# A change to a kernel

A Trainium2 kernel in raw Bass. Each change is traced through the code before it is run; then its result is given, and at the end why.

## The inputs

From the reference program:

~~~python
kernel_name = 'mk_seq_preln_d1_jaxref_r8_11cc29'
~~~

The reference program's inputs, by name, type and shape:

~~~text
L0_attn_x: float32 [4, 256, 512]
L0_attn_in_proj_w: float32 [18560, 512]
L0_attn_conv_w: float32 [10240, 1, 4]
L0_attn_conv_b: float32 [10240]
L0_attn_dt_bias: float32 [128]
L0_attn_A_log: float32 [128]
L0_attn_D: float32 [128]
L0_attn_norm_w: float32 [8192]
L0_attn_out_proj_w: float32 [512, 8192]
L0_ffn_w1: float32 [1792, 512]
L0_ffn_w1_scale: float32 [14, 4]
L0_ffn_w3: float32 [1792, 512]
L0_ffn_w3_scale: float32 [14, 4]
L0_ffn_w2: float32 [512, 1792]
L0_ffn_w2_scale: float32 [4, 14]
~~~

## The kernel

This version passes the check below. Parts that the changes do not touch are left out, as marked.

~~~python
from contextlib import ExitStack
import concourse.bass as bass
from concourse import mybir
F32 = mybir.dt.float32
F32R = mybir.dt.float32r
BF16 = mybir.dt.bfloat16
ALU = mybir.AluOpType
ACT = mybir.ActivationFunctionType
AX = mybir.AxisListType.X
P = 128
B, S, HID = 4, 256, 512
H, HD, N, G, K = 128, 64, 128, 8, 4
INTER = H * HD
TOK = B * S
HALF = TOK // 2
TT = TOK // P
KD = HID // P
TILES = INTER // P
TPG = TILES // G
PAR = K + 3
FF = 1792
FC = 256
NFC = FF // FC
# ... lines 24 to 31 stand in the diff
    def at(self, g, j, n):
        return g * (TPG * self.step + self.win) + j * self.step + (self.start + n)
    def window(self, g, n):
        return g * (TPG * self.step + self.win) + (TPG * self.step + self.start + n)
def over_tiles(eng, step, window):
    with eng.Fori(0, G - 1) as g:
        with eng.Fori(0, TPG // 2) as p:
# ... lines 39 to 41 left out
    with eng.Fori(0, TPG // 2 - 1) as p:
        step(G - 1, 2 * p, 0, True, True)
        step(G - 1, 2 * p + 1, 1, True, True)
    step(G - 1, TPG - 2, 0, True, False)
    step(G - 1, TPG - 1, 1, False, False)
    window(G - 1, False)
def over_chunks(eng, chunk):
    with eng.Fori(0, NFC // 2) as p:
        chunk(2 * p, 0, True)
        chunk(2 * p + 1, 1, True)
# ... lines 52 to 58 stand in the diff
        def sem(name):
            return ctx.enter_context(nc.semaphore(name))
        xhi = sb("xhi", [P, KD, TOK], F32R)
        xlo = sb("xlo", [P, KD, TOK], F32R)
        gated = sb("gated", [P, TPG, TOK])
        resid = sb("resid", [P, TT, HID])
        wo_hi = sb("wo_hi", [P, TPG, HID], F32R)
        wo_lo = sb("wo_lo", [P, TPG, HID], F32R)
        wo_raw = sb("wo_raw", [P, HID])
        w_raw = sb("w_raw", [P, 2, HID])
        w_hi = sb("w_hi", [P, 2, 2, HID], F32R)
        w_lo = sb("w_lo", [P, 2, 2, HID], F32R)
        g_hi = sb("g_hi", [P, 2, 4, P], F32R)
        g_lo = sb("g_lo", [P, 2, 4, P], F32R)
        v = sb("v", [P, 2, HALF])
        hs = sb("hs", [P, 2, TOK])
        gate = sb("gate", [P, 2, TOK])
        xdt = sb("xdt", [P, TT, P])
# ... lines 77 to 84 stand in the diff
        dt = sb("dt", [P, TT, H])
        ident = sb("ident", [P, P])
        upto = sb("upto", [P, P])
        ones = sb("ones", [P, 1])
        par_sb = sb("par_sb", [P, TILES, PAR])
        parbc_sb = sb("parbc_sb", [P, G, 2, K + 1])
        stats = sb("stats", [P, 2, 6])
        mv = sb("mv", [P, TT, 2])
        rstd = sb("rstd", [P, TT])
        minus_half = sb("minus_half", [P, TT])
        rg = sb("rg", [P, TT])
        qs = sb("qs", [P, 2, 4])
        qr = sb("qr", [P, 2, 4])
        flat = gated[:, :, :].rearrange("p a f -> p (a f)")
        xn = flat[:, 0:2 * HID].rearrange("p (a f) -> p a f", a=2)
        pre = [flat[:, i * TOK:(i + 1) * TOK] for i in range(TPG)]
        dtv, dte, dtu, dtl, dtq, dta = pre[1:7]
# ... lines 102 to 111 stand in the diff
        s1_sb, s3_sb, s2_sb = [xdt[:, i, 0:NFC * 8].rearrange("p (c n k) -> p c n k", c=NFC, n=2) for i in range(3)]
        six = [wo_hi[:, 2 * i:2 * i + 2, :].rearrange("p a f -> p (a f)") for i in range(4)] + \
              [wo_lo[:, 2 * i:2 * i + 2, :].rearrange("p a f -> p (a f)") for i in range(4)] + \
              [w_hi[:, i, :, :].rearrange("p a f -> p (a f)") for i in range(2)] + \
              [w_lo[:, i, :, :].rearrange("p a f -> p (a f)") for i in range(2)]
# ... lines 117 to 120 left out
        def bank(name):
            return ctx.enter_context(nc.psum_tensor(name, [P, HALF], F32))
        proj = [bank("proj0"), bank("proj1")]
        diff = [bank("diff0"), bank("diff1")]
        ybank = [bank("y0"), bank("y1")]
# ... lines 126 to 132 stand in the diff
        s_wdt = sem("wdt_loaded")
        s_ffs = sem("ffn_scales_loaded")
        s_const = sem("consts_made")
        s_wdt_split = sem("wdt_split")
# ... lines 137 to 153 left out
        s_dta = sem("dt_times_a")
        s_cum = sem("cumulative_sums")
        s_cumread = sem("cumulative_sums_read")
        s_part = [sem(f"exact_part{k}") for k in range(3)]
# ... lines 158 to 164 stand in the diff
        ready = Tally(sem("proj_ready"), 8, 4, 4)
        taken = Tally(sem("proj_taken"), 8, 4, 4)
        tap = Tally(sem("tap_done"), 6, 2, 4)
        convs = Tally(sem("conv_inner"), 12, 4, 8)
        tanh = Tally(sem("tanh_done"), 8, 4, 4)
        silu = Tally(sem("silu_done"), 6, 2, 4)
        turned = Tally(sem("hs_transposed"), 0, 2)
        xdts = Tally(sem("xdt_done"), 1, 2)
# ... lines 173 to 181 stand in the diff
        woraw = Tally(sem("wo_raw_loaded"), 0, 16)
        woscaled = Tally(sem("wo_scaled"), 0, 1)
        wohi = Tally(sem("wo_upper"), 0, 1)
        wolo = Tally(sem("wo_lower"), 1, 1)
        varr = Tally(sem("var_ready"), 0, 0, 1)
        rdone = Tally(sem("rms_done"), 0, 0, 2)
        rroot = Tally(sem("rms_root"), 0, 0, 1)
        zeroed = Tally(sem("squares_zeroed"), 1, 0, 1)
        ghi = Tally(sem("g_upper"), 1, 0, 16)
        glo = Tally(sem("g_lower"), 2, 0, 16)
        gused = Tally(sem("g_used"), 2, 0, 16)
        oadded = Tally(sem("out_added"), 2, 0, TT)
        cbr = Tally(sem("cb_ready"), 1, 0, 1)
        cbd = Tally(sem("cb_done"), 3, 0, 3)
# ... lines 196 to 210 left out
        def halves(t, h):
            return t[:, h * HALF:(h + 1) * HALF]
# ... lines 213 to 215 left out
        def _(sp):
            for t in range(TT):
                sp.dma_start(resid[:, t, :], x[t * P:(t + 1) * P, :]).then_inc(s_x[t], 16)
                if t == 1:
                    sp.dma_start(wdt_raw, wdt).then_inc(s_wdt, 16)
                    sp.dma_start(bias_bc, dt_bias.partition_broadcast(P)).then_inc(s_par, 16)
                    sp.dma_start(nega_bc, a_log.partition_broadcast(P)).then_inc(s_par, 16)
            sp.dma_start(par_sb[:, :, :], par).then_inc(s_par, 16)
            sp.dma_start(parbc_sb[:, :, :, :], parbc).then_inc(s_par, 16)
            def load_pair(n, before):
                for i in range(2):
                    if before is not None:
                        sp.wait_ge(split.sem, before + (i - 1))
# ... lines 229 to 260 stand in the diff
            over_tiles(sp, step, window)
            sp.wait_ge(yready.sem, yready.window(G - 1, 0))
            sp.wait_ge(mdone.sem, mdone.window(G - 1, 0))
            def load_ffn(c, first):
                for w, src in enumerate((w1, w3, w2)):
                    if not first:
                        sp.wait_ge(f_hid, 3 * c + w - 2)
                        sp.wait_ge(f_lod, 3 * c + w - 2)
                    sp.dma_start(f_raw[w], src[c, :, :]).then_inc(f_ld[w], 16)
            sp.dma_start(s1_sb[:, :, :, :], s1.partition_broadcast(P)).then_inc(s_ffs, 16)
            sp.dma_start(s3_sb[:, :, :, :], s3.partition_broadcast(P)).then_inc(s_ffs, 16)
            sp.dma_start(s2_sb[:, :, :, :], s2.partition_broadcast(P)).then_inc(s_ffs, 16)
            load_ffn(0, True)
            with sp.Fori(1, NFC) as c:
                load_ffn(c, False)
            for t in range(TT):
                sp.wait_ge(f_acc, TT * (NFC - 1) + t + 3)
                sp.dma_start(out[t * P:(t + 1) * P, :], resid[:, t, :]).then_inc(s_out, 16)
            sp.wait_ge(s_out, 16 * TT)
        @block.gpsimd
        def _(pool):
            e = nc.gpsimd
            pool.sem_inc(gdone.sem, 2)
            pool.sem_inc(sacc.sem, 2)
            pool.sem_inc(glo.sem, 2)
            pool.sem_inc(wolo.sem, 1)
            e.memset(ident[:, :], 0.0).then_inc(s_const, 1)
            e.memset(upto[:, :], 1.0).then_inc(s_const, 1)
            e.memset(after, 1.0).then_inc(s_const, 1)
            e.memset(minus_half[:, :], -0.5).then_inc(s_const, 1)
            pool.wait_ge(s_const, 4)
            e.affine_select(out=ident[:, :], in_=ident[:, :], compare_op=ALU.not_equal, fill=1.0,
                            base=0, pattern=[[-1, P]], channel_multiplier=1).then_inc(s_const, 1)
            e.affine_select(out=upto[:, :], in_=upto[:, :], compare_op=ALU.is_ge, fill=0.0,
                            base=0, pattern=[[1, P]], channel_multiplier=-1).then_inc(s_const, 1)
            e.affine_select(out=after, in_=after, compare_op=ALU.is_gt, fill=0.0,
                            base=0, pattern=[[-1, P]], channel_multiplier=1).then_inc(s_const, 1)
            def roots(n, at, first, count):
                pool.wait_ge(n["var"], at)
                cols = slice(first, first + count)
# ... lines 301 to 315 stand in the diff
            e.tensor_tensor(wo_lo[:, 0, :], wdt_raw, wo_hi[:, 0, :].bitcast(F32), ALU.subtract)\
                .then_inc(s_wdt_split, 1)
            def split_piece(slot, i, parts):
                pool.wait_ge(upper.sem, parts + (i + 1))
                e.tensor_tensor(w_lo[:, slot, i, :], w_raw[:, i, :],
                                w_hi[:, slot, i, :].bitcast(F32), ALU.subtract).then_inc(split.sem, 1)
            def split_pair(slot, parts):
                for i in range(2):
# ... lines 324 to 337 stand in the diff
                    split_pair(par_, split.at(g, j, 0))
                pool.wait_ge(wohi.sem, wohi.at(g, j, 1))
                e.tensor_tensor(wo_lo[:, bass.ds(j, 1), :].rearrange("p a f -> p (a f)"), wo_raw[:, :],
                                wo_hi[:, bass.ds(j, 1), :].rearrange("p a f -> p (a f)").bitcast(F32),
                                ALU.subtract).then_inc(wolo.sem, 1)
# ... lines 343 to 349 stand in the diff
                                    gate[:, par_:par_ + 1, h * HALF:(h + 1) * HALF], ALU.mult)\
                        .then_inc(gdone.sem, 1)
                for h in range(2 if nxt else 0):
                    pool.wait_ge(gdone.sem, gdone.at(g, j, h + 1))
                    pool.wait_ge(sacc.sem, sacc.at(g, j, h - 1))
                    pool.sem_inc(s_held_p)
                    one = gated[:, bass.ds(j, 1), h * HALF:(h + 1) * HALF]
                    e.tensor_tensor(sq[:, h:h + 1, :], one, one, ALU.mult).then_inc(sqs.sem, 1)
                pool.wait_ge(zeroed.sem, zeroed.at(g, 0, 0))
                for h in range(2):
                    pool.wait_ge(sqs.sem, sqs.at(g, j, h + 1))
                    pool.wait_ge(sacc.sem, sacc.at(g, j, h - 1))
                    e.tensor_tensor(halves(sqacc, h), halves(sqacc, h), sq[:, h, :], ALU.add)\
                        .then_inc(sacc.sem, 1)
            def window(g, nxt):
                def lower(i):
# ... lines 366 to 370 left out
                    e.tensor_tensor(g_lo[:, kk, :, :], gated[:, 4 * kk:4 * kk + 4, t * P:(t + 1) * P],
                                    g_hi[:, kk, :, :].bitcast(F32), ALU.subtract).then_inc(glo.sem, 1)
# ... lines 373 to 391 left out
            def dequantise(c, w):
                sc = (s1_sb, s3_sb, s2_sb)[w]
                pool.wait_ge(f_ld[w], 16 * c + 16)
                if w < 2:
                    raw = f_raw[w].rearrange("p (k n f) -> p n k f", k=KD, n=2)
                    scale = sc[:, bass.ds(c, 1), :, :].rearrange("p a n k -> p (a n) k")
                else:
                    raw = f_raw[w].rearrange("p (k n f) -> p k n f", k=2, n=4)
                    scale = sc[:, bass.ds(c, 1), :, :].rearrange("p a k n -> p (a k) n")
                shape = list(raw.shape)
                e.tensor_tensor(raw, raw, scale.unsqueeze(3).broadcast_to(shape), ALU.mult).then_inc(f_deq, 1)
            def ffn_lower(c, par_, w):
                pool.wait_ge(f_hid, 3 * c + w + 1)
                e.tensor_tensor(f_lo[par_][w], f_raw[w], f_hi[par_][w].bitcast(F32),
                                ALU.subtract).then_inc(f_lod, 1)
# ... lines 407 to 415 left out
        def _(act):
            e = nc.scalar
            act.sem_inc(ghi.sem, 1)
# ... lines 419 to 422 left out
            def upper_pair(slot, n):
                for i in range(2):
                    act.wait_ge(s_raw[i], 16 * n + 16)
                    e.copy(w_hi[:, slot, i, :], w_raw[:, i, :]).then_inc(upper.sem, 1)
            act.wait_ge(s_wdt, 16)
            e.copy(wo_hi[:, 0, :], wdt_raw).then_inc(s_wdt_split, 1)
# ... lines 429 to 433 left out
            e.activation(nega_bc, nega_bc, ACT.Exp).then_inc(s_expa, 1)
            for h in range(2):
                act.wait_ge(s_dtp, h + 1)
                e.copy(halves(dt_heads, h), ybank[h][:, :]).then_inc(s_dtc, 1)
            def tap3(h, weights, nready, vfree, banks=proj):
# ... lines 439 to 442 left out
                act.sem_inc(s_held_a)
                e.activation(v[:, h, :], banks[h][:, :], ACT.Identity, bias=weights(K), scale=weights(K - 1))\
                    .then_inc(tap.sem, 1)
# ... lines 446 to 452 left out
            def gate_tanh(dst, h, nready):
                act.wait_ge(ready.sem, nready)
                e.activation(halves(dst, h), proj[h][:, :], ACT.Tanh, scale=0.5).then_inc(tanh.sem, 1)
# ... lines 456 to 459 left out
            e.activation(dte, dtv, ACT.Abs).then_inc(s_abs, 1)
            act.wait_ge(s_abs, 1)
            e.activation(dtq, dte, ACT.Tanh, scale=0.5).then_inc(s_th, 1)
            act.wait_ge(s_th, 1)
            e.activation(dte, dte, ACT.Exp, scale=-1.0).then_inc(s_exp, 1)
# ... lines 465 to 475 left out
                    hs_tanh(bc[:, i, :], h, k0 + 2 * i + h + 1)
            w = bc_weights(0, 0)
            tap3(0, w, 5, 1, bc_banks[0][0])
            tap3(1, w, 6, 2, bc_banks[0][0])
# ... lines 480 to 534 stand in the diff
                act.wait_ge(woraw.sem, woraw.at(g, j, 16))
                act.wait_ge(gused.sem, gused.at(g, 0, 0))
                e.activation(wo_raw[:, :], wo_raw[:, :], ACT.Copy,
                             scale=par_sb[:, bass.ds(TPG * g + j, 1), K + 2:K + 3].rearrange("p a b -> p (a b)"))\
# ... lines 539 to 542 left out
                e.copy(wo_hi[:, bass.ds(j, 1), :].rearrange("p a f -> p (a f)"), wo_raw[:, :])\
                    .then_inc(wohi.sem, 1)
                if not nxt:
                    for h in range(2):
                        act.wait_ge(gdone.sem, gdone.at(g, j, h + 1))
                        act.wait_ge(sacc.sem, sacc.at(g, j, h - 1))
                        e.activation(sq[:, h:h + 1, :], gated[:, bass.ds(j, 1), h * HALF:(h + 1) * HALF],
                                     ACT.Square).then_inc(sqs.sem, 1)
            def window(g, nxt):
                def g_upper(i):
# ... lines 553 to 557 left out
                    e.copy(g_hi[:, kk, :, :], gated[:, 4 * kk:4 * kk + 4, t * P:(t + 1) * P]).then_inc(ghi.sem, 1)
                if nxt:
                    act.wait_ge(yready.sem, yready.window(g, 0))
# ... lines 561 to 577 left out
            def weights_upper(c, par_, w):
                act.wait_ge(f_deq, 3 * c + w + 1)
                e.copy(f_hi[par_][w], f_raw[w]).then_inc(f_hid, 1)
# ... lines 581 to 584 left out
            def tanh_half(c, t):
                act.wait_ge(f_gu, TT * c + t + 1)
                act.wait_ge(f_guf, TT * c + t + 1)
                e.activation(fh[:, t % 2, :], proj[t % 2][:, 0:FC], ACT.Tanh, scale=0.5).then_inc(f_th, 1)
# ... lines 589 to 607 left out
        def _(pe):
# ... lines 609 to 614 left out
            pe.sem_inc(yready.sem, 1)
            pe.sem_inc(gused.sem, 2)
            pe.sem_inc(f_tr, 2)
            pe.sem_inc(f_y, 2)
            def turn_x(n, t, src):
# ... lines 620 to 622 left out
                for k in range(KD):
                    mm = e.transpose(xbank[t % 4][:, k * P:(k + 1) * P], src[:, k * P:(k + 1) * P], ident[:, :])
                mm.then_inc(n["turned"], 1)
            pe.wait_ge(s_const, 7)
# ... lines 627 to 629 left out
            for h in range(2):
                pe.wait_ge(n1["lower"], TT // 2 * (h + 1))
                for k in range(KD):
                    mm = three(ybank[h][:, :], wo_hi[:, 0, k * P:(k + 1) * P], wo_lo[:, 0, k * P:(k + 1) * P],
                               xhi[:, k, h * HALF:(h + 1) * HALF], xlo[:, k, h * HALF:(h + 1) * HALF],
                               k == 0, k == KD - 1)
                mm.then_inc(s_dtp, 1)
            def project(slot, piece, h, nsplit, nfree, banks=proj):
# ... lines 638 to 640 left out
                for k in range(KD):
                    mm = three(banks[h][:, :], w_hi[:, slot, piece, k * P:(k + 1) * P],
# ... lines 643 to 645 left out
                mm.then_inc(ready.sem, 1)
# ... lines 647 to 651 left out
            dt_turned = (trb, misc)
            for h in range(2):
                pe.wait_ge(s_dtc, h + 1)
                for c in range(TT // 2):
                    first = h * HALF + c * P
                    mm = e.transpose(dt_turned[h][:, c * P:(c + 1) * P], dt_heads[:, first:first + P], ident[:, :])
                mm.then_inc(s_dtt, 1)
            for n in range(1, CUM_AFTER + 1):
                first_unit(n)
            pe.wait_ge(s_dta, 1)
            for c in range(TT):
# ... lines 663 to 672 stand in the diff
                pe.wait_ge(silu.sem, nsilu)
                for b in range(B):
                    first, second = 2 * b * P, (2 * b + 1) * P
                    cols = slice(b * P, (b + 1) * P)
                    e.matmul(diff[0][:, cols], bc[:, 0, first:first + P], bc[:, 1, first:first + P], start=True, stop=True)
# ... lines 678 to 684 stand in the diff
                def turn(h):
                    pe.wait_ge(silu.sem, silu.at(g, j, h - 1) if par_ else silu.at(g, j, 0))
                    pe.wait_ge(xdts.sem, xdts.at(g, j, h))
                    for c in range(4):
                        mm = e.transpose(trb[:, c * P:(c + 1) * P],
# ... lines 690 to 745 stand in the diff
                        if n == 2:
                            pe.wait_ge(mdone.sem, mdone.window(g, 0))
                        project(1, n // 2, n % 2, split.window(g, n // 2 - 1), taken.window(g, min(n - 1, 0)),
                                bc_banks[1][n // 2])
                pe.wait_ge(s_const, 14)
                pe.wait_ge(sacc.sem, sacc.window(g, 0))
                for t in range(TT):
                    mm = e.matmul(misc[:, t:t + 1], sqacc[:, t * P:(t + 1) * P], ones[:, :], start=True, stop=True)
                mm.then_inc(varr.sem, 1)
                pe.wait_ge(wolo.sem, wolo.window(g, 0))
                pe.wait_ge(ysum.sem, ysum.window(g, 0))
                for i in range(16):
# ... lines 758 to 761 left out
                    for k in range(4):
                        first, last = kk == 0 and k == 0, kk == 1 and k == 3
# ... lines 764 to 767 left out
                        mm = e.matmul(o, g_lo[:, kk, k, :], wo_hi[:, kt, :], start=False, stop=last)
                    mm.then_inc(gused.sem, 1)
# ... lines 770 to 779 left out
            def gate_up(c, par_, t):
                pe.wait_ge(f_lod, 3 * c + 2)
                pe.wait_ge(f_guf, TT * c + t + 1)
                for w in range(2):
                    for k in range(KD):
                        mm = three(proj[t % 2][:, w * FC:(w + 1) * FC],
# ... lines 786 to 788 left out
                mm.then_inc(f_gu, 1)
            gate_up(0, 0, 0)
            def chunk(c, par_, nxt):
                def down(t):
# ... lines 793 to 795 left out
                    for k in range(2):
                        mm = three(ybank[t % 2][:, :], ht_hi[:, t % 2, k, :], ht_lo[:, t % 2, k, :],
                                   f_hi[par_][2][:, k * HID:(k + 1) * HID], f_lo[par_][2][:, k * HID:(k + 1) * HID],
                                   k == 0, k == 1)
                    mm.then_inc(f_y, 1)
                for t in range(TT):
# ... lines 802 to 809 left out
                    for k in range(2):
                        mm = e.transpose(diff[t % 2][:, k * P:(k + 1) * P], fh[:, 2 + t % 2, k * P:(k + 1) * P], ident[:, :])
                    mm.then_inc(f_tr, 1)
# ... lines 813 to 815 left out
        def _(dve):
            e = nc.vector
            links = [0]
            def link(ins):
# ... lines 820 to 828 stand in the diff
            dve.sem_inc(f_acc, 2)
            def moments(t):
                link(e.bn_stats(stats[:, t % 2, :], resid[:, t, :]))
                e.bn_aggr(mv[:, t, :], stats[:, t % 2, :]).then_inc(s_mv, 1)
            def variances(n, nmv, first, count):
                dve.wait_ge(s_mv, nmv)
                cols = slice(first, first + count)
                e.tensor_scalar(rstd[:, cols], mv[:, cols, 1:2].rearrange("p t a -> p (t a)"), EPS, None, ALU.add)\
                    .then_inc(n["var"], 1)
            def normalise(dst, t):
                return e.tensor_scalar(dst, resid[:, t, :], mv[:, t, 0:1], rstd[:, t:t + 1],
                                       ALU.subtract, ALU.mult)
            def x_lower(n, t):
                dve.wait_ge(n["upper"], t + 1)
                cols = slice(t * P, (t + 1) * P)
                e.tensor_tensor(xlo[:, :, cols], xbank[t % 4][:, :].rearrange("p (k f) -> p k f", k=KD),
                                xhi[:, :, cols].bitcast(F32), ALU.subtract).then_inc(n["lower"], 1)
# ... lines 846 to 861 left out
            e.tensor_scalar(par_sb[:, :, 0:K + 1], par_sb[:, :, 0:K + 1], 0.5, None, ALU.mult).then_inc(s_halved, 1)
            e.tensor_scalar(parbc_sb[:, :, :, :], parbc_sb[:, :, :, :], 0.5, None, ALU.mult).then_inc(s_halved, 1)
            def conv_rest(h, weights, ntap, nconv, between=(), banks=proj):
                dve.wait_ge(tap.sem, ntap)
                dst, src = per_batch(v[:, h, :]), per_batch(banks[h][:, :])
                for d in range(1, K):
                    if d > 1:
                        dve.wait_ge(convs.sem, nconv + (d - 1))
                    e.scalar_tensor_tensor(dst[:, :, d:S], src[:, :, 0:S - d], weights(K - 1 - d),
                                           dst[:, :, d:S], ALU.mult, ALU.add)\
                        .then_inc(taken.sem if d == K - 1 else convs.sem, 1)
                    if d <= len(between):
                        between[d - 1]()
# ... lines 875 to 895 left out
            for h in range(2):
                dve.wait_ge(s_dtt, h + 1)
                e.tensor_tensor(halves(dtv, h).rearrange("p (t f) -> p t f", t=4),
                                dt_turned[h][:, :].rearrange("p (t f) -> p t f", t=4),
                                bias_bc.unsqueeze(1).broadcast_to([P, 4, H]), ALU.add).then_inc(s_dtv, 1)
            conv_rest(1, w, 2, 2)
            dve.wait_ge(s_exp, 1)
            e.tensor_scalar(dtu, dte, 1.0, None, ALU.add).then_inc(s_u, 1)
# ... lines 904 to 907 left out
            link(e.scalar_tensor_tensor(dte, dtu, -1.0, dte, ALU.add, ALU.subtract))
            link(e.scalar_tensor_tensor(dtq, dtq, 1.0, dte, ALU.add, ALU.mult))
            dve.wait_ge(s_ln, 1)
            link(e.scalar_tensor_tensor(dtq, dtq, -0.5, dtl, ALU.mult, ALU.add))
            link(e.scalar_tensor_tensor(dtq, dtv, 0.0, dtq, ALU.max, ALU.add))
            dt_flat = dt[:, :, :].rearrange("p t f -> p (t f)")
            link(e.tensor_scalar(dt_flat, dtq, 100.0, 0.0, ALU.min, ALU.max))
            dve.wait_ge(s_expa, 1)
            e.scalar_tensor_tensor(dta.rearrange("p (t f) -> p t f", t=TT), dt[:, :, :], -1.0,
                                   nega_bc.unsqueeze(1).broadcast_to([P, TT, H]), ALU.mult, ALU.mult)\
                .then_inc(s_dta, 1)
# ... lines 919 to 924 stand in the diff
                for kind, src in enumerate((diff[0], diff[1], misc)):
                    if kind == 1:
                        ins = e.tensor_copy(cb[:, kind, :], src[:, :])
                    else:
                        ins = e.tensor_tensor(cb[:, kind, :].rearrange("p (b f) -> p b f", b=B),
                                              src[:, :].rearrange("p (b f) -> p b f", b=B), mask, ALU.mult)
                    ins.then_inc(cbd.sem, 1)
            cbs_kept(1)
            def step(g, j, par_, nxt, nxt2):
                t = TPG * g + j
                y = hs[:, par_, :]
                def times_dt(h):
# ... lines 937 to 942 stand in the diff
                    e.tensor_tensor(dst, src, scale, ALU.mult).then_inc(xdts.sem, 1)
                def weigh(q):
# ... lines 945 to 978 stand in the diff
                        bc_tile(g + 1, i, tap.window(g, 0), convs.window(g, 0), tanh.window(g, 0),
                                bc_banks[1][i])
                dve.wait_ge(varr.sem, varr.window(g, 1))
                e.tensor_scalar(rg[:, :], misc[:, 0:TT], 1.0 / (4 * TPG * P), EPS, ALU.mult, ALU.add)\
# ... lines 983 to 985 left out
                e.tensor_scalar(rg[:, :], rg[:, :], 0.5, None, ALU.mult).then_inc(rdone.sem, 1)
                dve.wait_ge(rdone.sem, rdone.window(g, 2))
                for t in range(TT):
                    dve.wait_ge(gused.sem, gused.window(g, 2 * t + 2))
                    dve.wait_ge(oadded.sem, oadded.window(g, t - 1))
                    e.scalar_tensor_tensor(resid[:, t, :], ybank[t % 2][:, :], rg[:, t:t + 1], resid[:, t, :],
                                           ALU.mult, ALU.add).then_inc(oadded.sem, 1)
# ... lines 993 to 1015 left out
            def quantise(t, buf, blocks, link):
# ... lines 1017 to 1021 left out
                scale = q.unsqueeze(2).broadcast_to([P, blocks, QB])
# ... lines 1023 to 1044 left out
            def chunk(c, par_, nxt):
                def h_lower(t):
                    dve.wait_ge(f_hth, TT * c + t + 1)
                    e.tensor_tensor(ht_lo[:, t % 2, :, :], diff[t % 2][:, 0:FC].rearrange("p (a f) -> p a f", a=2),
                                    ht_hi[:, t % 2, :, :].bitcast(F32), ALU.subtract).then_inc(f_htl, 1)
                def add_y(t):
                    dve.wait_ge(f_y, TT * c + t + 3)
                    dve.wait_ge(f_acc, TT * c + t + 2)
                    e.tensor_tensor(resid[:, t, :], resid[:, t, :], ybank[t % 2][:, :], ALU.add).then_inc(f_acc, 1)
# ... lines 1054 to 1104 left out
~~~

## The check

Each version is built for the chip and then run in the instruction-level simulator with its race detector on. The run must end, and the outputs must be finite and agree with the reference within bounds. A version can fail by a data race, a semaphore race, a deadlock, NaN or inf, wrong values, a read of memory that it has not written, or a refusal by the build. The simulator fills memory that was never written with NaN and refuses most reads of bytes that still belong to an earlier tile. The race detector takes semaphore waits and drains, with what follows from them, as order. Queue order serves between TensorE's matmuls and transposes, except in the row-tile case below; on another engine it does not order a compute instruction's write after an earlier compute instruction's read, whatever the distance. It also counts as data races, when nothing orders them, two engines on one PSUM bank and 32-partition quadrant, reads included; two matmuls from different row tiles of one tiling mode into one bank and quadrant; and two Pool instructions in which different Q7 cores both read or both write the same 16 partitions, the cores being counted from each operand's start partition. A wait on an engine's compute instruction covers its earlier compute instructions. Most reads of SBUF or PSUM bytes last written under another tensor's name are refused, padding included.

## Change 1, to the kernel above

~~~diff
--- before.py
+++ after.py
@@ -24,8 +24,7 @@
 QB = 128
 FP8_MAX = 448.0
 EPS = 1e-5
-UNITS = 6
-SLOT = [0, 1, 2, 3, 0, 1]
+UNITS = 4
 class Tally:
     def __init__(self, sem, start, step, window=0):
         self.sem, self.start, self.step, self.win = sem, start, step, window
@@ -52,7 +51,7 @@
     chunk(NFC - 1, 0, False)
 def mamba_ffn(nc, x, win, wdt, par, parbc, dt_bias, a_log, wout, w1, w3, w2, s1, s3, s2, out):
     rows_r = nc.dram_tensor("rows_r", (3, H, TOK), BF16, kind="Internal").ap()
-    rows_l = nc.dram_tensor("rows_l", (3, B, H, 3, P), BF16, kind="Internal").ap()
+    grown = nc.dram_tensor("grown", (H, HALF), F32, kind="Internal").ap()
     with ExitStack() as ctx:
         def sb(name, shape, dt=F32):
             return ctx.enter_context(nc.sbuf_tensor(name, shape, dt))
@@ -77,8 +76,11 @@
         M = sb("M", [P, 4, HALF])
         bc = M[:, :, :].rearrange("p (a u) f -> p a (u f)", a=2)
         cb = sb("cb", [P, 3, HALF])
-        row_r = sb("row_r", [P, 2, 2, TOK], BF16)
-        row_l = sb("row_l", [P, 2, 2, 3 * P], BF16)
+        row_r = sb("row_r", [P, 2, TOK], BF16)
+        row_l = sb("row_l", [P, 2, 2 * P], BF16)
+        dt_rest = sb("dt_rest", [P, B, H])
+        xrest = sb("xrest", [P, B, P])
+        decayed = sb("decayed", [P, HALF])
         sq = sb("sq", [P, 2, HALF])
         after, bias_bc, nega_bc = [sq[:, 0, i * P:(i + 1) * P] for i in range(3)]
         sqacc = sb("sqacc", [P, TOK])
@@ -102,10 +104,8 @@
         wdt_raw = pre[7][:, 0:HID]
         dt_heads = xdt[:, :, :].rearrange("p t f -> p (t f)")
         acum, rem = dtv, dtu
-        rev, revrem = dte[:, 0:HALF], dte[:, HALF:TOK]
+        grow = dte[:, 0:HALF]
         r_part = flat[:, 4 * TOK:6 * TOK].bitcast(BF16)[:, 0:3 * TOK].rearrange("p (k f) -> p k f", k=3)
-        neg_part = flat[:, 6 * TOK:8 * TOK].bitcast(BF16)[:, 0:3 * TOK].rearrange("p (k f) -> p k f", k=3)
-        rev_part = pre[0].bitcast(BF16)[:, 0:3 * HALF].rearrange("p (k f) -> p k f", k=3)
         f_raw = [M[:, 0:2, :].rearrange("p a f -> p (a f)"), M[:, 2:4, :].rearrange("p a f -> p (a f)"),
                  cb[:, 0:2, :].rearrange("p a f -> p (a f)")]
         fh = flat[:, 3 * TOK:4 * TOK].rearrange("p (a f) -> p a f", a=4)
@@ -126,7 +126,6 @@
         trb = bank("trb")
         misc = bank("misc")
         xbank = proj + diff
-        dbank = diff + [misc]
         bc_banks = ((diff, proj), (proj, diff))
         s_x = [sem(f"x{t}_loaded") for t in range(TT)]
         s_par = sem("params_loaded")
@@ -158,7 +157,9 @@
         s_rest = sem("rest_of_parts")
         s_rows = sem("rows_stored")
         s_raw = [sem("w_raw0_loaded"), sem("w_raw1_loaded")]
-        s_rowq = [sem("rows_even_loaded"), sem("rows_odd_loaded")]
+        s_rowq = sem("rows_loaded")
+        s_grown = sem("decayed_loaded")
+        s_rest_dt = sem("dt_rest_made")
         s_out = sem("out_stored")
         split = Tally(sem("w_split"), 6, 2, 2)
         upper = Tally(sem("w_upper"), 6, 2, 2)
@@ -173,9 +174,10 @@
         dready = Tally(sem("diff_ready"), 0, UNITS)
         dbound = Tally(sem("diff_bounded"), 0, 4)
         edone = Tally(sem("exp_done"), 0, UNITS)
-        mdone = Tally(sem("decay_done"), 3, UNITS)
+        mdone = Tally(sem("decay_done"), 2, UNITS)
+        scaled = Tally(sem("past_scaled"), 0, 1)
         yready = Tally(sem("y_ready"), 1, 3)
-        ysum = Tally(sem("y_summed"), 2, 2)
+        ysum = Tally(sem("y_summed"), 3, 3)
         gdone = Tally(sem("gated_done"), 2, 2)
         sqs = Tally(sem("squares_done"), 0, 2)
         sacc = Tally(sem("squares_added"), 2, 2)
@@ -229,32 +231,36 @@
                     sp.dma_start(w_raw[:, i, :], win[n, i, :, :]).then_inc(s_raw[i], 16)
             for n in range(3):
                 load_pair(n, 2 * n if n else None)
-            def load_rows(t, par_):
-                sp.dma_start(row_r[0:3, par_, :, :], rows_r[:, bass.ds(2 * t, 2), :]).then_inc(s_rowq[par_], 16)
+            def load_rows(t):
+                sp.dma_start(row_r[0:3, :, :], rows_r[:, bass.ds(2 * t, 2), :]).then_inc(s_rowq, 16)
                 for k in range(3):
-                    sp.dma_start(row_l[3 + 4 * k:7 + 4 * k, par_, :, :].rearrange("b h f -> b (h f)"),
-                                 rows_l[k, :, bass.ds(2 * t, 2), :, :].rearrange("b h q f -> b (h q f)"))\
-                        .then_inc(s_rowq[par_], 16)
+                    sp.dma_start(row_l[3 + 4 * k:7 + 4 * k, :, :],
+                                 rows_r[k, bass.ds(2 * t, 2), :].rearrange("h (b f) -> b h f", b=B)).then_inc(s_rowq, 16)
+            def load_decayed(t):
+                for head in range(2):
+                    sp.dma_start(decayed[head * HD:(head + 1) * HD, :],
+                                 grown[bass.ds(2 * t + head, 1), :].rearrange("a f -> (a f)").partition_broadcast(HD))\
+                        .then_inc(s_grown, 16)
+            sp.wait_ge(s_cumread, 3)
+            sp.dma_start(grown, grow).then_inc(s_rows, 16)
             for k in range(3):
-                sp.wait_ge(s_part[k], 3)
+                sp.wait_ge(s_part[k], 1)
                 sp.dma_start(rows_r[k, :, :], r_part[:, k, :]).then_inc(s_rows, 16)
-                sp.dma_start(rows_l[k, :, :, 1, :].rearrange("b h l -> h b l"),
-                             rev_part[:, k, :].rearrange("h (b l) -> h b l", b=B)).then_inc(s_rows, 16)
-                for z in range(2):
-                    sp.dma_start(rows_l[k, :, :, 2 * z, :].rearrange("b h l -> h b l"),
-                                 neg_part[:, k, :].rearrange("h (b z l) -> h z b l", z=2, b=B)[:, z, :, :])\
-                        .then_inc(s_rows, 16)
-            sp.wait_ge(s_rows, 16 * 12)
+            sp.wait_ge(s_rows, 16 * 4)
             sp.wait_ge(s_const, 13)
-            load_rows(0, 0)
+            load_rows(0)
+            load_decayed(0)
             def step(g, j, par_, nxt, nxt2):
                 sp.wait_ge(wolo.sem, wolo.at(g, j, 0))
                 sp.dma_start(wo_raw[:, :], wout[TPG * g + j, :, :]).then_inc(woraw.sem, 16)
                 if nxt:
-                    sp.wait_ge(dready.sem, dready.at(g, j, 1))
-                    load_rows(TPG * g + j + 1, 1 - par_)
+                    sp.wait_ge(dready.sem, dready.at(g, j, UNITS))
+                    load_rows(TPG * g + j + 1)
                 if nxt2:
                     load_pair(9 * g + j + 3, split.at(g, j, 0))
+                if nxt:
+                    sp.wait_ge(scaled.sem, scaled.at(g, j, 1))
+                    load_decayed(TPG * g + j + 1)
             def window(g, nxt):
                 if nxt:
                     load_pair(9 * g + 11, split.window(g, 0))
@@ -301,15 +307,15 @@
                 e.tensor_tensor(rstd[:, cols], rstd[:, cols], minus_half[:, cols], ALU.pow).then_inc(n["rstd"], 1)
             roots(n1, 1, 0, TT // 2)
             roots(n1, 2, TT // 2, TT // 2)
-            e.memset(row_r[:, :, :, :], 0.0).then_inc(s_const, 1)
-            e.memset(row_l[:, :, :, :], 0.0).then_inc(s_const, 1)
+            e.memset(row_r[:, :, :], 0.0).then_inc(s_const, 1)
+            e.memset(row_l[:, :, :], 0.0).then_inc(s_const, 1)
             pool.wait_ge(s_const, 9)
-            e.memset(row_l[0:3, :, :, :], 1.0).then_inc(s_const, 1)
-            columns = row_r[:, :, :, :].rearrange("p a h (b f) -> p (a h) b f", b=B)
+            e.memset(row_l[0:3, :, :], 1.0).then_inc(s_const, 1)
+            columns = row_r[:, :, :].rearrange("p h (b f) -> p h b f", b=B)
             for k in range(3):
                 pool.wait_ge(s_const, 10 + k)
-                e.affine_select(out=columns, in_=columns, compare_op=ALU.not_equal, fill=1.0, base=-3 - 4 * k,
-                                pattern=[[0, 4], [-1, B], [0, S]], channel_multiplier=1).then_inc(s_const, 1)
+                e.affine_select(out=columns, in_=columns, compare_op=ALU.not_equal, fill=-1.0, base=-3 - 4 * k,
+                                pattern=[[0, 2], [-1, B], [0, S]], channel_multiplier=1).then_inc(s_const, 1)
             e.memset(ones[:, :], 1.0).then_inc(s_const, 1)
             e.memset(sqacc[:, :], 0.0).then_inc(zeroed.sem, 1)
             pool.wait_ge(s_wdt_split, 1)
@@ -324,14 +330,11 @@
                     split_piece(slot, i, parts)
             split_pair(0, 0)
             split_pair(1, 2)
-            wholes = ((acum, rem, r_part), (rev, revrem, rev_part))
-            for i, (whole, rest, parts) in enumerate(wholes):
-                pool.wait_ge(s_part[0], i + 1)
-                e.tensor_tensor(rest, whole, parts[:, 0, :], ALU.subtract).then_inc(s_rest, 1)
-            for i, (whole, rest, parts) in enumerate(wholes):
-                pool.wait_ge(s_rest, i + 1)
-                pool.wait_ge(s_part[1], i + 1)
-                e.tensor_tensor(parts[:, 2, :], rest, parts[:, 1, :], ALU.subtract).then_inc(s_part[2], 1)
+            pool.wait_ge(s_part[0], 1)
+            e.tensor_tensor(rem, acum, r_part[:, 0, :], ALU.subtract).then_inc(s_rest, 1)
+            pool.wait_ge(s_rest, 1)
+            pool.wait_ge(s_part[1], 1)
+            e.tensor_tensor(r_part[:, 2, :], rem, r_part[:, 1, :], ALU.subtract).then_inc(s_part[2], 1)
             split_pair(1, 4)
             def step(g, j, par_, nxt, nxt2):
                 if nxt2:
@@ -343,7 +346,7 @@
                 pool.wait_ge(ghi.sem, ghi.at(g, 0, 0))
                 pool.wait_ge(glo.sem, glo.at(g, 0, 0))
                 for h in range(2):
-                    pool.wait_ge(ysum.sem, ysum.at(g, j, h + 1))
+                    pool.wait_ge(ysum.sem, ysum.at(g, j, 3))
                     pool.wait_ge(taken.sem, taken.at(g, j, 0))
                     e.tensor_tensor(gated[:, bass.ds(j, 1), h * HALF:(h + 1) * HALF],
                                     hs[:, par_:par_ + 1, h * HALF:(h + 1) * HALF],
@@ -480,55 +483,43 @@
             act.wait_ge(s_cum, 2)
             for h in range(2):
                 e.copy(halves(acum, h), ybank[h][:, :]).then_inc(s_cumread, 1)
-            e.copy(rev, misc[:, :]).then_inc(s_cumread, 1)
-            act.wait_ge(s_cumread, 3)
+            act.wait_ge(s_cumread, 2)
             e.copy(r_part[:, 0, :], acum).then_inc(s_part[0], 1)
-            e.copy(rev_part[:, 0, :], rev).then_inc(s_part[0], 1)
+            e.activation(grow.rearrange("h (b l) -> h b l", b=B),
+                         acum.rearrange("h (b z l) -> h z b l", b=B, z=2)[:, 1, :, :], ACT.Exp).then_inc(s_cumread, 1)
+            e.activation(dt_rest[:, :, :].rearrange("p b h -> p (b h)"), misc[:, :], ACT.Exp).then_inc(s_rest_dt, 1)
             hs_tanh(bc[:, 0, :], 0, 5)
             hs_tanh(bc[:, 0, :], 1, 6)
-            act.wait_ge(s_part[0], 2)
-            e.activation(neg_part[:, 0, :], r_part[:, 0, :], ACT.Copy, scale=-1.0).then_inc(s_part[0], 1)
             act.wait_ge(s_rest, 1)
             e.copy(r_part[:, 1, :], rem).then_inc(s_part[1], 1)
-            act.wait_ge(s_rest, 2)
-            e.copy(rev_part[:, 1, :], revrem).then_inc(s_part[1], 1)
             w = bc_weights(0, 1)
             tap3(0, w, 7, 3, bc_banks[0][1])
             tap3(1, w, 8, 4, bc_banks[0][1])
-            act.wait_ge(s_part[1], 2)
-            e.activation(neg_part[:, 1, :], r_part[:, 1, :], ACT.Copy, scale=-1.0).then_inc(s_part[1], 1)
             hs_tanh(bc[:, 1, :], 0, 7)
-            act.wait_ge(s_part[2], 2)
-            e.activation(neg_part[:, 2, :], r_part[:, 2, :], ACT.Copy, scale=-1.0).then_inc(s_part[2], 1)
             hs_tanh(bc[:, 1, :], 1, 8)
             upper_pair(1, 2)
             def step(g, j, par_, nxt, nxt2):
-                def decay(q):
-                    act.wait_ge(dready.sem, dready.at(g, j, q + 1))
-                    e.activation(dbank[q % 3][:, :], dbank[q % 3][:, :], ACT.Exp).then_inc(edone.sem, 1)
                 def decays(q):
                     for n in (q, q + 1):
                         act.wait_ge(dready.sem, dready.at(g, j, n + 1))
-                        e.activation(dbank[n % 3][:, :], dbank[n % 3][:, :], ACT.Relu, scale=-1.0)\
+                        e.activation(diff[n % 2][:, :], diff[n % 2][:, :], ACT.Relu, scale=-1.0)\
                             .then_inc(dbound.sem, 1)
                     for n in (q, q + 1):
-                        act.wait_ge(dbound.sem, dbound.at(g, j, n + 1 if q == 0 else n - 1))
-                        e.activation(dbank[n % 3][:, :], dbank[n % 3][:, :], ACT.Exp, scale=-1.0)\
+                        act.wait_ge(dbound.sem, dbound.at(g, j, n + 1))
+                        e.activation(diff[n % 2][:, :], diff[n % 2][:, :], ACT.Exp, scale=-1.0)\
                             .then_inc(edone.sem, 1)
                 decays(0)
                 w = tile_weights(TPG * g + j + 1)
                 if nxt:
                     tap3(0, w, ready.at(g, j, 1), silu.at(g, j, -1))
-                decay(2)
-                decay(3)
                 if nxt:
                     tap3(1, w, ready.at(g, j, 2), silu.at(g, j, 0))
                     act.wait_ge(gdone.sem, gdone.at(g, j, 0))
                     hs_tanh(hs[:, 1 - par_, :], 0, taken.at(g, j, 1))
+                decays(2)
                 if nxt2:
                     act.wait_ge(ready.sem, ready.at(g, j, 0))
                     upper_pair(par_, 9 * g + j + 3)
-                decays(4)
                 if nxt:
                     hs_tanh(hs[:, 1 - par_, :], 1, taken.at(g, j, 2))
                     gate_tanh(gate[:, 1 - par_, :], 0, ready.at(g, j, 3))
@@ -663,10 +654,8 @@
                 mm = e.matmul(ybank[c // 4][:, (c % 4) * P:(c % 4 + 1) * P], dta[:, c * P:(c + 1) * P],
                               upto[:, :], start=True, stop=True)
             mm.then_inc(s_cum, 1)
-            for b in range(B):
-                mm = e.matmul(misc[:, b * P:(b + 1) * P], dta[:, 2 * b * P:(2 * b + 1) * P],
-                              after, start=True, stop=True)
-            mm.then_inc(s_cum, 1)
+            e.matmul(misc[:, :].rearrange("p (b h) -> p b h", b=B), after,
+                     dta.rearrange("p (b z h) -> p z b h", b=B, z=2)[:, 0, :, :], start=True, stop=True).then_inc(s_cum, 1)
             for n in range(CUM_AFTER + 1, 8):
                 first_unit(n)
             def cbs(nsilu):
@@ -678,7 +667,8 @@
                     e.matmul(diff[1][:, cols], bc[:, 0, first:first + P], bc[:, 1, second:second + P], start=True, stop=True)
                     mm = e.matmul(misc[:, cols], bc[:, 0, second:second + P], bc[:, 1, second:second + P], start=True, stop=True)
                 mm.then_inc(cbr.sem, 1)
-            pe.wait_ge(s_cumread, 3)
+            pe.wait_ge(s_cumread, 2)
+            pe.wait_ge(s_rest_dt, 1)
             cbs(6)
             def step(g, j, par_, nxt, nxt2):
                 t = hs[:, par_, :]
@@ -690,56 +680,50 @@
                                          t[:, h * HALF + c * P:h * HALF + (c + 1) * P], ident[:, :])
                     mm.then_inc(turned.sem, 1)
                 def exponents(q):
-                    kind, head = q // 2, q % 2
-                    pe.wait_ge(mdone.sem, mdone.at(g, j, q - 2))
-                    at_l = row_r[:, par_, head, :].rearrange("p (b z l) -> p z b l", b=B, z=2)[:, int(kind > 0), :, :]
-                    e.matmul(dbank[q % 3][:, :].rearrange("p (b l) -> p b l", b=B),
-                             row_l[:, par_, head, kind * P:(kind + 1) * P], at_l,
-                             start=True, stop=True).then_inc(dready.sem, 1)
+                    z, head = q // 2, q % 2
+                    pe.wait_ge(mdone.sem, mdone.at(g, j, q - 1))
+                    at_l = row_r[:, head, :].rearrange("p (b z l) -> p z b l", b=B, z=2)[:, z, :, :]
+                    e.matmul(diff[q % 2][:, :].rearrange("p (b l) -> p b l", b=B),
+                             row_l[:, head, z * P:(z + 1) * P], at_l, start=True, stop=True).then_inc(dready.sem, 1)
                 def unit(n):
                     project(1 - par_, n // 2, n % 2, split.at(g, j, n // 2 - 1), taken.at(g, j, n - 1))
-                def y_first():
-                    pe.wait_ge(mdone.sem, mdone.at(g, j, 2))
+                def y_past():
                     pe.wait_ge(xdts.sem, xdts.at(g, j, 2))
                     pe.wait_ge(ysum.sem, ysum.at(g, j, 0))
+                    for b in range(B):
+                        mm = e.matmul(misc[:, b * P:(b + 1) * P], xrest[:, b, :], cb[:, 1, b * P:(b + 1) * P],
+                                      start=True, stop=True)
+                    mm.then_inc(yready.sem, 1)
+                def y_own():
+                    pe.wait_ge(mdone.sem, mdone.at(g, j, UNITS))
                     pe.wait_ge(oadded.sem, oadded.at(g, 0, 0))
                     for b in range(B):
-                        for head in range(2):
-                            mm = e.matmul(ybank[b // 2][head * HD:(head + 1) * HD, (b % 2) * S:(b % 2) * S + P],
-                                          xdt[:, 2 * b, head * HD:(head + 1) * HD],
-                                          M[:, SLOT[head], b * P:(b + 1) * P], start=True, stop=True)
-                    mm.then_inc(yready.sem, 1)
-                def y_second():
-                    pe.wait_ge(mdone.sem, mdone.at(g, j, 6))
-                    for b in range(B):
-                        for part in range(2):
+                        for z in range(2):
                             for head in range(2):
-                                mm = e.matmul(
-                                    ybank[b // 2][head * HD:(head + 1) * HD, (b % 2) * S + P:(b % 2 + 1) * S],
-                                    xdt[:, 2 * b + part, head * HD:(head + 1) * HD],
-                                    M[:, SLOT[2 + 2 * part + head], b * P:(b + 1) * P],
-                                    start=(part == 0), stop=(part == 1))
+                                first = (b % 2) * S + z * P
+                                mm = e.matmul(ybank[b // 2][head * HD:(head + 1) * HD, first:first + P],
+                                              xdt[:, 2 * b + z, head * HD:(head + 1) * HD],
+                                              M[:, 2 * z + head, b * P:(b + 1) * P], start=True, stop=True)
                         if b % 2:
                             mm.then_inc(yready.sem, 1)
                 turn(0)
-                pe.wait_ge(s_rowq[par_], (TPG * 32) * g + 32 * j + (64 - 32 * par_))
+                pe.wait_ge(s_rowq, (TPG * 64) * g + 64 * j + 64)
                 pe.wait_ge(cbd.sem, cbd.at(g, 0, 0))
                 exponents(0)
                 exponents(1)
                 if nxt:
                     unit(0)
                 turn(1)
+                if nxt:
+                    unit(1)
                 exponents(2)
                 exponents(3)
                 if nxt:
-                    unit(1)
-                y_first()
-                exponents(4)
-                exponents(5)
-                if nxt:
                     unit(2)
+                y_past()
+                if nxt:
                     unit(3)
-                y_second()
+                y_own()
             def window(g, nxt):
                 if nxt:
                     for n in range(4):
@@ -820,9 +804,9 @@
                 ins.then_inc(s_dve, 1)
                 links[0] += 1
                 dve.wait_ge(s_dve, links[0])
-            dve.sem_inc(mdone.sem, 3)
+            dve.sem_inc(mdone.sem, 2)
             dve.sem_inc(xdts.sem, 1)
-            dve.sem_inc(ysum.sem, 2)
+            dve.sem_inc(ysum.sem, 3)
             dve.sem_inc(oadded.sem, 2)
             dve.sem_inc(f_guf, 2)
             dve.sem_inc(f_htl, 2)
@@ -919,6 +903,9 @@
             gate_silu(gate[:, 0, :], 1, 4)
             bc_tile(0, 0, 2, 4, 4, bc_banks[0][0])
             bc_tile(0, 1, 2, 4, 4, bc_banks[0][1])
+            dve.wait_ge(s_rest_dt, 1)
+            e.tensor_tensor(dt_rest[:, :, :], dt_rest[:, :, :],
+                            dt[:, :, :].rearrange("p (b z) h -> p z b h", z=2)[:, 0, :, :], ALU.mult).then_inc(s_rest_dt, 1)
             def cbs_kept(ncb):
                 dve.wait_ge(cbr.sem, ncb)
                 mask = upto[:, :].unsqueeze(1).broadcast_to([P, B, P])
@@ -937,6 +924,10 @@
                     dve.wait_ge(turned.sem, turned.at(g, j, h + 1))
                     if h == 0:
                         dve.wait_ge(yready.sem, yready.at(g, j, 0))
+                    early = trb[:, :].rearrange("p (b z a f) -> p z b a f", b=2, z=2, a=2)[:, 0, :, :, :]
+                    rest = dt_rest[:, 2 * h:2 * h + 2, bass.ds(2 * t, 2)].unsqueeze(3).broadcast_to([P, 2, 2, HD])
+                    e.tensor_tensor(xrest[:, 2 * h:2 * h + 2, :].rearrange("p b (a f) -> p b a f", a=2), early, rest,
+                                    ALU.mult)
                     src = trb[:, :].rearrange("p (c a f) -> p c a f", c=4, a=2)
                     dst = xdt[:, 4 * h:4 * h + 4, :].rearrange("p c (a f) -> p c a f", a=2)
                     scale = dt[:, 4 * h:4 * h + 4, bass.ds(2 * t, 2)].unsqueeze(3).broadcast_to([P, 4, 2, HD])
@@ -945,34 +936,38 @@
                     dve.wait_ge(edone.sem, edone.at(g, j, q + 1))
                     if q == 0:
                         dve.wait_ge(cbd.sem, cbd.at(g, 0, 0))
-                    if q == 4:
-                        dve.wait_ge(yready.sem, yready.at(g, j, 1))
-                    e.tensor_tensor(M[:, SLOT[q], :], dbank[q % 3][:, :], cb[:, q // 2, :], ALU.mult)\
+                    e.tensor_tensor(M[:, q, :], diff[q % 2][:, :], cb[:, 2 * (q // 2), :], ALU.mult)\
                         .then_inc(mdone.sem, 1)
+                def scale_past():
+                    dve.wait_ge(yready.sem, yready.at(g, j, 1))
+                    dve.wait_ge(s_grown, (TPG * 32) * g + 32 * j + 32)
+                    e.tensor_tensor(misc[:, :], misc[:, :], decayed[:, :], ALU.mult).then_inc(scaled.sem, 1)
                 w = tile_weights(t + 1)
                 times_dt(0)
                 weigh(0)
                 weigh(1)
                 times_dt(1)
                 if nxt:
-                    conv_rest(0, w, tap.at(g, j, 1), convs.at(g, j, 0),
-                              (lambda: weigh(2), lambda: weigh(3)))
+                    conv_rest(0, w, tap.at(g, j, 1), convs.at(g, j, 0))
                     conv_rest(1, w, tap.at(g, j, 2), convs.at(g, j, 2),
                               (lambda: hs_silu(hs[:, 1 - par_, :], 0, tanh.at(g, j, 1)),))
-                else:
-                    weigh(2)
-                    weigh(3)
-                weigh(4)
-                weigh(5)
+                weigh(2)
+                weigh(3)
                 if nxt:
                     hs_silu(hs[:, 1 - par_, :], 1, tanh.at(g, j, 2))
                     gate_silu(gate[:, 1 - par_, :], 0, tanh.at(g, j, 3))
+                scale_past()
+                if nxt:
                     gate_silu(gate[:, 1 - par_, :], 1, tanh.at(g, j, 4))
                 own = tile_weights(t)
                 for h in range(2):
                     dve.wait_ge(yready.sem, yready.at(g, j, h + 2))
                     e.scalar_tensor_tensor(halves(y, h), halves(y, h), own(K + 1), ybank[h][:, :],
                                            ALU.mult, ALU.add).then_inc(ysum.sem, 1)
+                dve.wait_ge(scaled.sem, scaled.at(g, j, 1))
+                dve.wait_ge(ysum.sem, ysum.at(g, j, 2))
+                late = y.rearrange("p (b z l) -> p z b l", b=B, z=2)[:, 1, :, :]
+                e.tensor_tensor(late, late, misc[:, :].rearrange("p (b l) -> p b l", b=B), ALU.add).then_inc(ysum.sem, 1)
             def window(g, nxt):
                 if nxt:
                     for i in range(2):
~~~

### Trace

Step 1. The hunks in order.
- UNITS goes 6 to 4; SLOT is gone.
- `rows_l` gives way to DRAM `grown`.
- row_r and row_l shrink; dt_rest, xrest and decayed are new in SBUF.
- `grow` replaces rev, revrem, rev_part and neg_part.
- dbank is gone; s_rowq becomes one semaphore; s_grown, s_rest_dt and `scaled` are new. mdone starts at 2; ysum becomes (3,3).
- SP stores grown and three row parts, then loads rows and decayed per step.
- Pool constants use fill -1; one split chain remains; the gate waits for ysum 3.
- ACT writes grow and dt_rest with Exp, then runs decays(0) and decays(2).
- PE has one cumulative matmul into misc, exponents on diff only, then y_past and y_own.
- DVE multiplies dt_rest, writes xrest, scales misc and adds the late half.

Step 2. Space. row_r drops 8192 to 4096 bytes per partition, and row_l drops 3072 to 1024. Added are dt_rest 4·128·4 = 2048, xrest 2048 and decayed 512·4 = 2048. Saved 6144, added 6144: the total is unchanged.

Step 3. Row contents. row_l rows 0..2 are ones, set by Pool. Rows 3+4k..6+4k come from `rows_r[k, ...]` arranged as b h f. row_r rows 0..2 hold the parts, and row 3+4k+b is -1 in batch b's columns. The product is r(l) - r(s), whose sign suits Relu with scale -1 followed by Exp with scale -1. The s_const counts are 4, 7, 9, 10, 13, 14, so SP's wait for 13 and PE's for 14 hold.

Step 4. Does `after` give the right remainder? It keeps p > s, so out[s, b, h] sums dta over p > s in the first half. The output is 4·128 = 512 fp32 columns, one bank. Exp of it, times dt of z=0, weights the early x. grow is Exp of acum over z=1, stored [H, b l] and broadcast over 64 partitions per head. The decay from s to l factors correctly, and cb kind 1 stays unmasked.

Step 5. DRAM handoff. SP waits `s_cumread, 3`, the Exp that writes grow, then stores it. Each part waits s_part[k] ≥ 1. The wait for 16·4 covers four stores, and the loads follow. grow lies over dte, whose last DVE reads precede s_dta; PE waits for s_dta and ACT waits s_cum 2 after it. That overwrite is ordered.

Step 6. Load counts. load_rows issues 1 + 3 DMAs, 64 per step, and PE waits 64·(8g+j)+64. load_decayed issues two, 32 per step, and DVE waits 32·(8g+j)+32. Reloads wait dready at UNITS (all four exponents have read the rows) and scaled at 1 (decayed has been read). The counts agree for the first, middle and last tile.

Step 7. The diff banks. `mdone.at(g, j, q - 1)` with start 2 means q=2 waits for 3 in step 0, which is the first weigh. q=3 waits for 4, the second. q=0 of step 1 waits for 2+4-1 = 5, which is weigh(2); q=1 waits for 6, weigh(3). Each bank's reader is finished before it is rewritten. ACT writes with dbound and edone between its own accesses.

Step 8. Can the steps deadlock? PE issues exponents 0,1, unit 0, turn(1), unit 1, exponents 2,3, unit 2, y_past, unit 3, y_own. ACT does decays(0), tap3(0) on unit 0, tap3(1) on unit 1, hs_tanh, decays(2). DVE does conv_rest for both halves before weigh(2). unit 2 wants taken 1, which conv_rest(0) gives without exponents 2. scale_past needs y_past, which sits behind unit 2 only. y_own needs weigh(3), which precedes scale_past. No cycle appears; in the last step, nxt false, only the y chain remains.

Step 9. misc. y_past waits ysum.at 0, = 3 plus 3 per step, so the preceding late add has read misc. scale_past writes misc after yready 1, and the late add waits `scaled.at(g, j, 1)` and ysum 2. PE's window write of misc waits sacc.window, downstream of the gate, which waits ysum 3. Initially cbs writes misc after s_rest_dt ≥ 1, ACT's read. No bank conflict is seen in the printed lines.

Step 10. xrest. Its instruction has no increment, but the next DVE instruction increments xdts and covers it; y_past waits xdts.at 2. Rewriting waits `yready.at(g, j, 0)`, the preceding step's full three, y_past included. trb is rewritten by turn(1) only after xdts 1. These are ordered.

Step 11. dt_rest. ACT writes it and increments s_rest_dt to 1. DVE waits `dve.wait_ge(s_rest_dt, 1)`, multiplies in place and increments to 2. Who waits for 2? The semaphore is new, so every use stands in the diff: PE waits for 1, DVE waits for 1, nobody for 2. The first reader is times_dt(0) of step (0,0), `e.tensor_tensor(xrest[...], early, rest, ALU.mult)`, also on DVE.

Step 12. Could another wait cover it? Between write and read DVE waits cbr ≥ 1, turned ≥ 1 and yready ≥ 1. cbr comes from PE after silu 6, s_cumread 2 and s_rest_dt 1. The silus come from DVE before the multiply. turn(0) waits silu.at(0,0,0) = 6 and xdts 1, a preset. PE's cbd wait comes after turn(0), and DVE's own cbd wait sits in weigh(0), after times_dt(0). yready 1 is PE's preset. None follows from the multiply or from a later DVE instruction.

Step 13. Does queue order serve? The Trainium skill's Vector engine page says the drain does not make a same-engine read-after-write safe without a semaphore. It says one intervening DVE op removes the measured staleness, and three cbs_kept ops intervene, so values would likely be right. The detector, however, orders only by waits and drains outside TensorE. No drain stands between the multiply and the xrest product, so the pair is unordered.

Step 14. Weighing. Counts, banks, arithmetic and progress close. The one open pair is the dt_rest write and its first read, present on every schedule because no wait reaches 2. The forecast is a data race on dt_rest at the first step.

Verdict before the run: it fails with a data race (chance of passing: 10 in 100).

### Result

The version failed with a data race.

~~~text
RaceCondition: Single-core race (core 0)
READ(dt_rest) without proper synchronization with prior op WRITE(dt_rest) which is DVE instruction #72, but this READ is only synchronized with DVE instructions through #71.
Prior Instruction I-5249 : DVE TensorTensor wait:S[dt_rest_made]>=1 out=[dt.float32@dt_rest_set:[[512, 128], [1, 512]]] in=[dt.float32@dt_rest_set:[[512, 128], [1, 512]], dt.float32@dt_set:[[1024, 128], [256, 4], [1, 128]]] op=AluOpType.mult  update:S[dt_rest_made]++1
Current Instruction I-5284 : DVE TensorTensor out=[dt.float32@xrest_set:[[512, 128], [1, 256]]] in=[dt.float32@trb_set:[[512, 128], [256, 2], [1, 128]], dt.float32@dt_rest_set:R[DVE_tmp_5293][[512, 128], [128, 2], [1, 2], [0, 64]]] op=AluOpType.mult 
~~~

## Trying a fix

Steps 11 to 13 found it. The message's WRITE is the in-place multiply that raises `dt_rest_made` to 2, DVE instruction #72; the READ is the xrest product in `times_dt`, ordered only through #71. A wait for 2 between them is missing.

~~~diff
--- before.py
+++ after.py
@@ -918,4 +918,5 @@
                     ins.then_inc(cbd.sem, 1)
             cbs_kept(1)
+            dve.wait_ge(s_rest_dt, 2)
             def step(g, j, par_, nxt, nxt2):
                 t = TPG * g + j
~~~

ACT raises `s_rest_dt` once and the multiply raises it once, so a wait for 2 is reached and covers the write before any xrest product. Nothing rewrites `dt_rest`, so one wait ahead of the steps serves them all. The multiply depends on nothing after the wait, hence no deadlock and no space is added. The remaining risk is a second fault in the new y_past and misc chain or in left-out lines. Chance of passing: 83 in 100.

The patched version passed the check.

The run confirms that `dve.wait_ge(s_rest_dt, 2)` closes the pair and that no second fault shows in the simulator; the patched version was not run on a chip. The patch cures the fault, keeps all of the change and adds one wait before the steps. The three instructions of `cbs_kept(1)` still need not wait for the product. Placing the wait directly after the product would also do. The forecast's risk in left-out lines did not appear.

## Why change 1 failed

The deciding rule is the check's own: outside TensorE, queue order does not order a read after an earlier write, and only semaphore waits and drains, with what follows from them, do.

Before the change there was no `dt_rest`. The per-step product read `trb` and `dt`, and the last write of `dt`, `link(e.tensor_scalar(dt_flat, dtq, 100.0, 0.0, ALU.min, ALU.max))`, is followed by `link`'s own wait on `s_dve`. The new in-place product has an increment but no such wait.

On a chip, likely only the checker objects (not run). The Trainium skill's Vector engine page calls same-engine read-after-write unsafe without a semaphore, but measured that one intervening DVE op removes the staleness, and here three intervene.

The trace in hindsight. The forecast was right, and steps 11 to 13 reached the real pair.

Step 8 is false in "sits behind unit 2 only": in PE order `y_past` also follows `exponents(2)`, `exponents(3)` and units 0 and 1, and it waits `xdts.at(g, j, 2)` and `ysum.at(g, j, 0)`. All of these are supplied before `scale_past`, so its conclusion of no cycle stands.

Steps 5, 8 and 9 rest partly on left-out lines. The pass of the patched version settles, for the simulator, the doubts about counts, banks, deadlock and values.

To carry over. When a change adds a write on an engine other than TensorE whose result a later instruction of the same engine reads, look between the two for a drain or a wait that covers the write: a wait on the value that the write itself raises, on one that a later compute instruction of that engine raises, or on something that follows from either. A wait on the earlier producer's value, or ops in between, does not order the pair for the race detector.
